# A change to a kernel

A Trainium2 kernel in raw Bass. Each change is traced through the code before it is run; then its result is given, and at the end why.

## The inputs

From the reference program:

~~~python
kernel_name = 'mk_gnn_ffn_d1_gnn_r8_8cf8da'
~~~

The reference program's inputs, by name, type and shape:

~~~text
x: float32 [12500, 256]
src: int32 [200000]
dst: int32 [200000]
L0_gnn_W0_self: float32 [256, 256]
L0_gnn_W0_neigh: float32 [256, 256]
L0_gnn_b0: float32 [256]
L0_gnn_W1_self: float32 [256, 256]
L0_gnn_W1_neigh: float32 [256, 256]
L0_gnn_b1: float32 [256]
L0_gnn_W2_self: float32 [256, 256]
L0_gnn_W2_neigh: float32 [256, 256]
L0_gnn_b2: float32 [256]
L0_ffn_attention_mask: float32 [8, 1, 1, 512]
L0_ffn_wr: float32 [256, 1]
L0_ffn_br: float32 [1]
L0_ffn_w1: float32 [256, 1024]
L0_ffn_b1: float32 [1024]
L0_ffn_w2: float32 [1024, 256]
L0_ffn_b2: float32 [256]
~~~

## The kernel

This version passes the check below. Parts that the changes do not touch are left out, as marked.

~~~python
from contextlib import ExitStack
import numpy as np
import concourse.bass as bass
from concourse import mybir
ALU = mybir.AluOpType
ACT = mybir.ActivationFunctionType
AX = mybir.AxisListType
F32 = mybir.dt.float32
BF16 = mybir.dt.bfloat16
I32 = mybir.dt.int32
P = 128
GROUP = 4
RING = 16
RING_BLOCKS = RING // GROUP
LN_EPS = 1e-5
LAYERS = 3
PEEL = 6
LAST_LOOPED = 96
BATCH = 4
FIN_BUFS = 18
DENSE = 4
CHUNKS_PER_BLOCK = 4
GROUP_NODES = 4
COUNT_COLS = 100
DENSE_AT = 6
COUNT_AT = 4
COUNT_LOOPED = 4
SLOT_GROUPS = 4
COUNT_RING = 4
def gnn_ffn_program(nc, x, src, dst, w_self, w_neigh, b_gnn, wr, br, w1, b1, w2, b2, out):
    N, D = x.shape
    E = src.shape[0]
    H = w1.shape[1]
    KD, KH = D // P, H // P
    NT = -(-N // P)
    TAIL_ROWS = N - (NT - 1) * P
    TILES = -(-E // P)
    TAIL_EDGES = E - (TILES - 1) * P
    BLOCKS = -(-TILES // GROUP)
    TURN_TILES = RING
    HALF_TILES = TURN_TILES // 2
    HALF_BLOCKS = HALF_TILES // GROUP
    PADDED = -(-TILES // TURN_TILES) * TURN_TILES
    PADDED_BLOCKS = PADDED // GROUP
    TURNS_PER_LAYER = PADDED // TURN_TILES
    FULL_TURNS = BLOCKS // RING_BLOCKS
    LAST_BLOCKS = BLOCKS - FULL_TURNS * RING_BLOCKS
    PAIRS = BLOCKS + NT - 1
    CHUNKS = -(-PADDED // P)
    WHOLE = TILES // P
    SELECTED = max(1, N // 2) - 1
    DIGIT = 3
    TRIALS = 2 ** DIGIT - 1
    ROUNDS = (6, 6)
    BATCHES = NT // BATCH + 1
    BLOCK_BITS = BLOCKS.bit_length()
    assert 3 * BLOCK_BITS < 31 and NT % 2 == 0
    assert NT == LAST_LOOPED + 2 and BATCHES % 4 == 1 and RING >= 4 * BATCH and PAIRS % RING_BLOCKS == 0 and FULL_TURNS == TURNS_PER_LAYER - 1
    FFN_ROUNDS = 6
    T0_MAX = FULL_TURNS - 1
    COUNT_GROUPS = DENSE * P // GROUP_NODES
    COUNT_TURNS = COUNT_GROUPS // 8
    COUNT_END = COUNT_AT + COUNT_GROUPS // SLOT_GROUPS
    DENSE_BLOCKS = -(-NT // CHUNKS_PER_BLOCK)
    LOOPED_BLOCKS = DENSE_BLOCKS - 1
    DENSE_LAST = DENSE_AT + LOOPED_BLOCKS
    DENSE_WINDOWS = DENSE_LAST + 1
    REJOINED = DENSE_WINDOWS + 2 * DENSE - 1
    CLEAN = REJOINED + 4
    COUNT_LOOPS = [(COUNT_LOOPED, COUNT_END, 2), (COUNT_END, LAST_LOOPED, 2)]
    assert SLOT_GROUPS == 4 and (COUNT_LOOPED - COUNT_AT) % 2 == 0 and COUNT_LOOPED % 2 == 0 and COUNT_LOOPED >= 4
    TILE_BITS = TILES.bit_length()
    DENSE_LOOPS = [(DENSE_AT, DENSE_LAST, 2), (CLEAN, LAST_LOOPED, 2)]
    LOAD_LOOPS = [(DENSE_AT, DENSE_LAST - 2, 2), (CLEAN, LAST_LOOPED, 2)]
    assert COUNT_COLS == DENSE_BLOCKS * CHUNKS_PER_BLOCK and GROUP_NODES * COUNT_COLS < 512 and DENSE % 4 == 0
    assert LOOPED_BLOCKS % 2 == 0 and CLEAN % 2 == 0 and COUNT_END % 2 == 0 and COUNT_END < LAST_LOOPED
    assert COUNT_GROUPS == P and (NT - 1) % CHUNKS_PER_BLOCK == 1
    assert ROUNDS[0] == FFN_ROUNDS
    FIN_BATCHES = LAST_LOOPED // BATCH
    assert LAST_LOOPED % BATCH == 0 and FIN_BATCHES <= 2 * FIN_BUFS
    assert KD == 2 and NT > LAST_LOOPED + 1 and TAIL_EDGES < P and PADDED_BLOCKS > BLOCKS
    def rows(n):
        return TAIL_ROWS if isinstance(n, int) and n == NT - 1 else P
    table = [nc.dram_tensor(f"table{l}", (N, D), F32).ap() for l in range(LAYERS)]
    idx_dram = nc.dram_tensor("idx_dram", (P, PADDED + TURN_TILES), I32).ap()
    counts_dram = nc.dram_tensor("counts_dram", (DENSE_BLOCKS, P, COUNT_TURNS, CHUNKS_PER_BLOCK * 32), F32).ap()
    yw_dram = nc.dram_tensor("yw_dram", (N, D), F32).ap()
    with ExitStack() as ctx:
        def sb(name, shape, dt=F32):
            return ctx.enter_context(nc.sbuf_tensor(name, shape, dt))
        def psum(name, shape):
            return ctx.enter_context(nc.psum_tensor(name, shape, F32))
        def sem(name):
            return ctx.enter_context(nc.semaphore(name))
# ... lines 95 to 110 left out
        DENSE_A = COUNT_TURNS * CHUNKS_PER_BLOCK * 32
        DENSE_T = CHUNKS_PER_BLOCK * D
# ... lines 113 to 122 left out
        def build_area(cols):
            used[0] += cols
            return dense[:, used[0] - cols:used[0]]
# ... lines 126 to 139 left out
        zeros = sb("zeros", [P, P], BF16)
        ones = sb("ones", [P, P + 2])
        ones_bf = ones[:].bitcast(BF16)
        xb = [sb(f"xb{p}", [P, D]) for p in range(2)]
        feat = [sb(f"feat{p}", [P, D]) for p in range(2)]
        x1 = [sb(f"x1_{p}", [P, D]) for p in range(2)]
        featT = [sb(f"featT{p}", [P, KD, P]) for p in range(2)]
        spare = sb("spare", [P, BATCH * D])
        flag, cand = (sb(name, [P, NT])[:] for name in ("flag", "cand"))
        rest = sb("rest", [P, D])
        hidT = [sb(f"hidT{p}", [P, KH, P]) for p in range(2)]
        w_gnn2 = hidT[0][:].rearrange("p k n -> p (k n)").rearrange("p (k n) -> p k n", k=KD)
        yw = [sb(f"yw{p}", [P, D]) for p in range(2)]
        stats4 = [sb(f"stats4_{p}", [P, BATCH, 6]) for p in range(2)]
        mv4 = [sb(f"mv4_{p}", [P, BATCH, 2]) for p in range(2)]
        sd4 = [sb(f"sd4_{p}", [P, BATCH]) for p in range(2)]
        rstd4 = [sb(f"rstd4_{p}", [P, BATCH]) for p in range(2)]
        shift4 = [sb(f"shift4_{p}", [P, BATCH]) for p in range(2)]
        stats = [sb(f"stats{p}", [P, 6]) for p in range(2)]
        mv = [sb(f"mv{p}", [P, 2]) for p in range(2)]
        sd = [sb(f"sd{p}", [P, 1]) for p in range(2)]
        rstd = [sb(f"rstd{p}", [P, 1]) for p in range(2)]
        eps = sb("eps", [P, 1])
        ends_count = sb("ends_count", [P, 1])[:]
        group_end = sb("group_end", [P, 1])[:]
        deg = sb("deg", [P, 1])
        inv_deg = sb("inv_deg", [P, NT])
        weight = sb("weight", [P, NT])
        fin = [area[:, k * BATCH * D:(k + 1) * BATCH * D].rearrange("p (b d) -> p b d", d=D)
               for area, bufs in ((dense[:], 6), (gath[:].rearrange("p r d -> p (r d)"), 4), (spare[:], 1), (dst_f[:], 1),
                                  (w1_sb.rearrange("p k n -> p (k n)"), 2), (w2_flat, 2),
                                  (hidT[0][:].rearrange("p k n -> p (k n)"), 1),
                                  (hidT[1][:].rearrange("p k n -> p (k n)"), 1))
               for k in range(bufs)]
        FIN_AFTER_SUMS, FIN_AFTER_FFN = 6, 12
        lower_nodes = bias[:, 0, 0:P]
        fin_tail = y32
        assert len(fin) == FIN_BUFS
        part, trial, gains = (stats4[0][:].rearrange("p b s -> p (b s)")[:, k * TRIALS:(k + 1) * TRIALS]
                              for k in range(3))
        sel = inv_deg
        tied_counts = stats4[1][:].rearrange("p b s -> p (b s)")[:, 0:1]
        agg = [psum(f"agg{p}", [P, 512]) for p in range(2)]
        tp = psum("tp", [P, KD, 256])
        hid = psum("hid", [P, 2, 512])
        y0 = psum("y0", [P, 512])
        lo0 = psum("lo0", [P, 512])
        count_ps = psum("count_ps", [P, 512])
        dense_banks = [None, (lo0[:], hid[:, 1, :]), (lo0[:], count_ps[:])]
        dense_ps = [banks and [t[:, h * D:(h + 1) * D] for t in banks for h in range(2)] for banks in dense_banks]
        window_ids = [None if bank is None else [bank[:, p * P:(p + 1) * P] for p in range(2)]
                      for bank in (hid[:, 0, :], count_ps[:], None)]
        yb = [y0[:], hid[:, 0, :]]
        def product_ps(phase, p):
            return y0[:] if phase == 1 else yb[p]
        zT = [hidT[p][:, 0:2 * KD, :] for p in range(2)]
        totals_ps = agg[0][:, 0:TRIALS]
        tied_ps = agg[1][0:NT, 0:1]
        earlier_ps = tp[:, 0, 0:NT]
        hT = hid[:, 1, 0:KD * P].rearrange("p (k n) -> p k n", k=KD)
        FREE_WINDOWS = 48
        at = [FREE_WINDOWS * D]
        def scratch(cols, dt=F32):
            a = resid[:].rearrange("p n d -> p (n d)")[:, at[0]:at[0] + cols]
            at[0] += cols
            return a if dt == F32 else a.bitcast(dt)
        last_dst = scratch(BLOCKS, I32)
        last_win = scratch(BLOCKS, I32)
        last_winf = scratch(BLOCKS)
        before = scratch(BLOCKS)
        edge_i = scratch(2 * CHUNKS * P, I32).rearrange("p (s c e) -> p s c e", s=2, e=P)
        edge_f = scratch(2 * CHUNKS * P).rearrange("p (s c e) -> p s c e", s=2, e=P)
        idx_all = scratch(CHUNKS * P, I32)
        win_cnt = scratch(1)
        win_block = scratch(NT + 2, I32).rearrange("p (j t) -> p j t", t=2)
        shifted = scratch(NT, I32).rearrange("p (t j) -> p t j", t=2)
        assert at[0] <= LAST_LOOPED * D
        consts = sem("consts")
        w_loaded = sem("w_loaded")
        edges_loaded = sem("edges_loaded")
        last_loaded = sem("last_loaded")
        prep = sem("prep")
        bcast_ready = sem("bcast_ready")
        ends_T = sem("ends_T")
        edge_T = sem("edge_T")
        edge_T_copied = sem("edge_T_copied")
        steps_ready = sem("steps_ready")
        idx_stored = sem("idx_stored")
        idx_loaded = [sem(f"idx_loaded{h}") for h in range(2)]
        ids_ready = sem("ids_ready")
        src_loaded = sem("src_loaded")
        src_split = sem("src_split")
        ends_bcast = sem("ends_bcast")
        ends_done = sem("ends_done")
        group_T = sem("group_T")
        groups_ready = sem("groups_ready")
        count_hots = sem("count_hots")
        count_used = sem("count_used")
        count_ready = sem("count_ready")
        count_copied = sem("count_copied")
        counts_stored = sem("counts_stored")
        counts_loaded = [sem(f"counts_loaded{p}") for p in range(2)]
# ... lines 242 to 250 left out
        onehot_ready = sem("onehot_ready")
# ... lines 252 to 286 left out
        gelu_ready = sem("gelu_ready")
# ... lines 288 to 308 left out
        N_CONSTS = 12
        N_WEIGHTS = 16 * (2 * (LAYERS - 1) + LAYERS + 4)
        def upto(phase, n):
            return n + ((phase - 1) * NT + 1)
        def turned(phase, n):
            return n + ((phase - 2) * NT + 1)
        def over_windows(eng, depth, loops, slot):
            at_slot = 0
            for part, (begin, end, unroll) in enumerate(loops):
                for w in range(at_slot, begin):
                    slot(w, w // 2, w % 2, None)
                with eng.Fori(0, (end - begin) // unroll) as i:
                    for j in range(unroll):
                        slot(i * unroll + (begin + j), i * (unroll // 2) + (begin + j) // 2, (begin + j) % 2,
                             (part, i, j))
                at_slot = end
            for w in range(at_slot, NT + depth):
                slot(w, w // 2, w % 2, None)
        def window_of(layer, n, part):
            if layer == 0 or not exists(n):
                return n
            if isinstance(n, int):
                if n < DENSE_WINDOWS:
                    return n + DENSE
                if n < REJOINED:
                    turn, other = divmod(n - DENSE_WINDOWS, 2)
                    return DENSE_WINDOWS + DENSE + turn if other else turn
                return n
            return n + DENSE if part[0] == 0 else n
        def gathered(layer, w):
            return layer == 0 or not isinstance(w, int) or w >= DENSE
        def sub_spans(eng, first, end, parts):
            shift = parts.bit_length() - 1
            cuts = [eng.snap((first * (parts - k) + end * k) >> shift) for k in range(1, parts)]
            return list(zip([first] + cuts, cuts + [end]))
        def pair_spans(eng, first, end, parts):
            shift = parts.bit_length() - 1
            cuts = [eng.snap((first * (parts - k) + end * k) >> shift) if k else first for k in range(parts)]
            cuts = [eng.snap(cut + ((cut + end) & 1)) for cut in cuts]
            return list(zip(cuts, cuts[1:] + [end]))
        def parity(w, p):
            return w % 2 if isinstance(w, int) else p
        def first_block(eng):
            return (eng.value_load(skipped[0:1, 0:1], min_val=0, max_val=T0_MAX),
                    eng.value_load(skipped[0:1, 1:2], min_val=1, max_val=FULL_TURNS))
        def exists(n):
            return not isinstance(n, int) or 0 <= n < NT
        def earlier(half, p, delay):
            return half - (delay - p + 1) // 2
        def col(n):
            return bass.ds(n, 1) if not isinstance(n, int) else slice(n, n + 1)
        def half_of(layer, half, part, w):
            if isinstance(w, int):
                return w // 2
            return half + DENSE // 2 if layer and part[0] == 0 else half
        def window_rows(t, n):
            return t[n * P:n * P + rows(n), :] if isinstance(n, int) else t[bass.ds(n * P, P), :]
        def pair_blocks(eng):
            found = []
            def first_last(w_half, p):
                if p == 0:
                    packed = eng.value_load(win_blocks[0:1, col(w_half)], min_val=0, max_val=2 ** (3 * BLOCK_BITS) - 1)
                    mask = 2 ** BLOCK_BITS - 1
                    found[:] = [eng.snap(value, min_val=0, max_val=BLOCKS - 1) for value in
                                (packed & mask, (packed >> BLOCK_BITS) & mask, packed >> (2 * BLOCK_BITS))]
                return found[p], found[p + 1]
            return first_last
        def count_slot(w, part):
            if isinstance(w, int):
                return w - COUNT_AT if COUNT_AT <= w < COUNT_LOOPED else None
            return part[1] * 2 + (COUNT_LOOPED - COUNT_AT + part[2]) if part[0] == 0 else None
        def groups_of(slot):
            return [slot * SLOT_GROUPS + k for k in range(SLOT_GROUPS)]
        def group_bounds(eng):
            ends = []
            def end_of(value):
                return eng.snap(value, min_val=0, max_val=TILES - 1)
            def bounds_of(slot, first):
                def packed(k):
                    return eng.value_load(group_pairs[0:1, col(slot * 2 + k)], min_val=0, max_val=2 ** (2 * TILE_BITS) - 1)
                if first:
                    ends[:] = [end_of(packed(0) >> TILE_BITS)]
                bounds = []
                for k in range(SLOT_GROUPS // 2):
                    here = packed(k + 1)
                    mid, end = end_of(here & (2 ** TILE_BITS - 1)), end_of(here >> TILE_BITS)
                    bounds += [(ends[0], mid), (mid, end)]
                    ends[:] = [end]
                return bounds
            return bounds_of
        def over_batches(eng, slot, first, last):
            if first == 0:
                for q in range(4):
                    slot(0, q)
                first = 1
            if last > first:
                with eng.Fori(first, min(last, BATCHES // 4)) as turn:
                    for q in range(4):
                        slot(turn, q)
            if last > BATCHES // 4:
                for q in range(4):
                    slot(BATCHES // 4, q)
        def batch(turn, q, delay):
            b = turn * 4 + (q - delay)
            return None if isinstance(b, int) and not 0 <= b < BATCHES else b
        def batch_windows(b):
            n = b * BATCH
            return range(n, NT) if isinstance(b, int) and b == BATCHES - 1 else [n + i for i in range(BATCH)]
        def batch_turn(turn, q, delay, scale):
            return turn * scale + (scale if q >= delay else 0)
        def window_span(t, n):
            return t[bass.ds(n * P, BATCH * P), :].rearrange("(b p) d -> p b d", p=P)
        block = ctx.enter_context(nc.Block())
        @block.sync
        def _(sp):
            def load_x(turn, q):
                b = batch(turn, q, 0)
                if b is None:
                    return
                if not isinstance(turn, int) or turn:
                    sp.wait_ge(x0_loaded[q], turn * 16)
                if isinstance(b, int) and b == BATCHES - 1:
# ... lines 431 to 480 left out
                def relay_turn(it, blocks):
                    for h in range(2):
                        for q in range(h * HALF_BLOCKS, (h + 1) * HALF_BLOCKS):
                            if q < blocks:
                                turns = FULL_TURNS + (q < LAST_BLOCKS)
                                sp.wait_ge(landed[q], it * (16 * GROUP) + landed_base[q < LAST_BLOCKS])
                            sp.sem_inc(rows_ready, 1)
                        sp.dma_start(idx_ring[:, h, :],
                                     idx_dram[:, bass.ds(it * TURN_TILES + (h + 2) * HALF_TILES, HALF_TILES)]
                                     ).then_inc(idx_loaded[h], 16)
# ... lines 491 to 536 left out
                def gather_turn(it, blocks):
                    for h in range(2):
                        pool.wait_ge(idx_loaded[h], it * 16 + idx_base)
                        for q in range(h * HALF_BLOCKS, min((h + 1) * HALF_BLOCKS, blocks)):
                            pool.wait_ge(slots_free, it * RING_BLOCKS + q + free_base)
                            pool.sem_inc(pool_turn, 1)
                            for j in range(q * GROUP, (q + 1) * GROUP):
                                i = j - h * HALF_TILES
                                g.indirect_dma_start(gath[:, j, 0:D], None, table[layer][:, :],
                                                     bass.IndirectOffsetOnAxis(ap=idx_ring[:, h, i:i + 1], axis=0)
                                                     ).then_inc(landed[q], 16)
# ... lines 548 to 555 left out
        def _(pe):
# ... lines 557 to 561 left out
            pe.wait_ge(prep, 3)
            mm(y0[:, 0:BLOCKS - 1], ones[0:1, 0:P], last_winf[0:1, 0:BLOCKS - 1], start=True, stop=True
               ).then_inc(bcast_ready, 1)
            pe.wait_ge(prep, 5)
# ... lines 566 to 573 left out
            def transposes(phase, n, p):
                pe.wait_ge(feat_ready, turned(phase, n))
                if phase == 2 and isinstance(n, int) and n == 0:
                    pe.wait_ge(zT_ready, NT)
                else:
                    pe.wait_ge(featT_ready, upto(phase, n - 1))
                r = rows(n)
                for k in range(KD):
                    last = nc.tensor.transpose(tp[:, k, 0:r], feat[p][0:r, k * P:(k + 1) * P], ident[0:r, 0:r])
                last.then_inc(tp_ready, 1)
            def layer_product(phase, n, p):
                pe.wait_ge(featT_ready, upto(phase, n))
                if phase == 1 and (not isinstance(n, int) or n):
                    pe.wait_ge(self_ready, n)
                elif phase > 1:
                    pe.wait_ge(self_ready, upto(phase, n - 2))
                r = rows(n)
                for k in range(KD):
                    w = w_gnn[:, k, phase, :] if phase < 2 else w_gnn2[:, k, :]
                    last = mm(product_ps(phase, p)[0:r, :], featT[p][:, k, 0:r], w, start=(k == 0), stop=(k == KD - 1))
                last.then_inc(mm_ready, 1)
            def transposes_z(n, p):
                pe.wait_ge(mean_ready, n + 1)
                pe.wait_ge(ln_copied, n + 1)
                if not isinstance(n, int) or n:
                    pe.wait_ge(zT_ready, n)
                r = rows(n)
                for k in range(KD):
                    for h, z in enumerate((feat[p], xb[p])):
                        last = nc.tensor.transpose(tp[:, h, k * P:k * P + r], z[0:r, k * P:(k + 1) * P],
                                                   ident[0:r, 0:r])
                last.then_inc(z_tp_ready, 1)
            def product0(n, p):
                pe.wait_ge(zT_ready, n + 1)
                if not isinstance(n, int) or n:
                    pe.wait_ge(featT_ready, n)
                r = rows(n)
                for m in range(KD):
                    for k in range(2 * KD):
                        h = k // KD
                        last = mm(hT[:, m, 0:r], w_gnn[:, k % KD, 0, h * D + m * P:h * D + (m + 1) * P],
                                  zT[p][:, k, 0:r], start=(k == 0), stop=(k == 2 * KD - 1))
                last.then_inc(hT_ready, 1)
            pe_blocks = pair_blocks(pe)
            def count_ends():
                pe.wait_ge(src_split, 1)
                sums = (TILES - 1 + 511) // 512
                for c in range(sums):
                    cols = min(512, TILES - 1 - c * 512)
                    if c:
                        pe.wait_ge(ends_done, c)
                    mm(count_ps[:, 0:cols], ident[:, P - 1:P].to_broadcast([P, P]), dst_f[:, c * 512:c * 512 + cols],
                       start=True, stop=True).then_inc(ends_bcast, 1)
                pe.wait_ge(ends_done, sums + 1)
                nc.tensor.transpose(count_ps[0:1, 0:P], ends_count, ident[:]).then_inc(group_T, 1)
            def count_group(g, bounds, halved):
                lo, end = bounds
                flags = dict(start=False, skip_group_check=True)
                def count_tile(t, stop):
                    slot = pe.snap((t + g) % COUNT_RING)
                    pe.wait_ge(count_hots, t + g + 1)
                    return mm(count_ps[:, 0:GROUP_NODES * COUNT_COLS], low_hots[:, bass.ds(slot, 1), :],
                              key_hots[:, bass.ds(slot, 1), :], stop=stop, **flags)
                def count_tiles(a, b):
                    with pe.If(a < b):
                        with pe.Fori(a, b) as t:
                            count_tile(t, False).then_inc(count_used, 1)
                def opened():
                    pe.wait_ge(count_copied, g + 2)
                    mm(count_ps[:, 0:1], zeros[:], ones_bf[:, 0:1], start=True, stop=False, skip_group_check=True)
                def closed(begin):
                    count_tiles(begin, end)
                    count_tile(end, True).then_inc(count_ready, 1)
                def whole():
                    opened()
                    closed(lo)
# ... lines 650 to 652 left out
                def first_half():
                    opened()
                    count_tiles(lo, mid)
                return [first_half, lambda: closed(mid)]
            def dense_block(layer, k, p, last_block=False):
# ... lines 658 to 664 left out
                for c in range(2 if last_block else CHUNKS_PER_BLOCK):
                    if c == CHUNKS_PER_BLOCK // 2:
                        yield
                    r = TAIL_ROWS if last_block and c == 1 else P
                    for w in range(DENSE):
                        ends = last_block and c == 1
                        last = mm(dense_ps[layer][w], counts[p][0:r, w * P:(w + 1) * P, c], node_rows[p][0:r, c, :],
                                  start=False, stop=ends, skip_group_check=True)
                last.then_inc(dense_done, 1)
            def dense_step(layer, s, p, part):
                if isinstance(s, int):
                    if s == DENSE_AT - 1:
                        for t in dense_banks[layer]:
                            mm(t[:, 0:1], zeros[:], ones_bf[:, 0:1], start=True, stop=False, skip_group_check=True)
                    elif s == DENSE_LAST:
                        yield from dense_block(layer, LOOPED_BLOCKS, 0, last_block=True)
                    elif DENSE_AT <= s < DENSE_LAST:
                        yield from dense_block(layer, s - DENSE_AT, (s - DENSE_AT) % 2)
                elif part[0] == 0:
                    yield from dense_block(layer, s - DENSE_AT, part[2])
            def aggregate(layer, n, half, p, part, between=()):
# ... lines 686 to 698 left out
                while parts < len(between) + 1:
                    parts *= 2
                if layer == 2 and (not isinstance(n, int) or n >= 2):
                    pe.wait_ge(o_ready, n - 1)
                elif layer == 2:
                    pe.wait_ge(feat_ready, turned(2, NT - 2 + n))
                elif layer == 1 and (not isinstance(n, int) or n >= 2):
                    pe.wait_ge(feat_ready, turned(2, n - 2))
                elif layer == 1:
                    pe.wait_ge(mean_ready, NT - 2 + n + 1)
                elif not isinstance(n, int) or n >= 2:
                    pe.wait_ge(mean_ready, n - 1)
                cols = D + 1 if layer == 0 else D
# ... lines 712 to 714 left out
                def block_products(b, slot, last_block=False):
                    base = pe.snap((b % RING_BLOCKS) * GROUP)
                    pe.wait_ge(onehot_ready, b + w + pe_base[layer][0])
                    pe.wait_ge(rows_ready, b + pe_base[layer][1])
                    for j in range(GROUP):
                        tile_rows = gath[:, bass.ds(base, GROUP), :][:, j:j + 1, 0:cols]
                        flags = ends if last_block and j == GROUP - 1 else free
                        last = mm(agg[p][:, 0:cols], onehot[:, slot * GROUP + j, :], tile_rows, start=False, **flags)
                    return last
# ... lines 724 to 740 left out
            pe_base = [(1, 1)] + [[pe.snap(pe_left * (RING_BLOCKS * layer) + (layer * (blocks - RING_BLOCKS * FULL_TURNS) + 1))
                                   for blocks in (PAIRS - DENSE, PADDED_BLOCKS)] for layer in range(1, LAYERS)]
            pe_groups = group_bounds(pe)
            def slot_layer0(w, half, p, part):
# ... lines 745 to 752 left out
                if isinstance(w, int) and w == COUNT_AT - 2:
                    pieces = [count_ends]
                elif slot is not None:
                    halved = isinstance(w, int) and w == COUNT_AT
                    steps = [count_group(g, b, halved) for g, b in
                             zip(groups_of(slot), pe_groups(slot, w == COUNT_AT if part is None else part[2] == 0))]
                    opening, *pieces = [piece for pair in steps for piece in pair]
                    opening()
# ... lines 761 to 778 left out
            def ffn_up(n, p):
                pe.wait_ge(featT_ready, upto(3, n))
                if not isinstance(n, int) or n:
                    pe.wait_ge(gelu_ready, n)
                r = rows(n)
                for j in range(KH):
                    for k in range(KD):
                        last = mm(hid[:, j // 4, (j % 4) * P:(j % 4) * P + r], w1_sb[:, k, j * P:(j + 1) * P],
                                  featT[p][:, k, 0:r], start=(k == 0), stop=(k == KD - 1))
                last.then_inc(f1_ready, 1)
            def ffn_down(n, p):
                pe.wait_ge(gelu_ready, n + 1)
                if not isinstance(n, int) or n:
                    pe.wait_ge(yw_ready, n)
                r = rows(n)
                for j in range(KH):
                    last = mm(y0[0:r, 0:D], hidT[p][:, j, 0:r], w2_sb[:, j, :], start=(j == 0), stop=(j == KH - 1))
                last.then_inc(y_ready, 1)
            pe.wait_ge(w1_loaded, 32)
            pe.wait_ge(self_ready, upto(2, NT - 1))
            def slot_ffn(w, half, p, part):
                def up():
                    if exists(w - 3):
                        ffn_up(w - 3, 1 - p)
# ... lines 803 to 817 left out
            def total(i):
                pe.wait_ge(part_ready, i + 1)
                mm(totals_ps, ones[:, 0:P], part, start=True, stop=True).then_inc(total_ready, 1)
# ... lines 821 to 843 left out
        def _(dve):
# ... lines 845 to 853 left out
            def statistics(turn, q):
                b, p = batch(turn, q, 0), q % 2
                if b is None:
                    return
                done = turn * 4 + (q + 1)
# ... lines 859 to 869 left out
            def normalise4(turn, q):
                b, p = batch(turn, q, 1), 1 - q % 2
                if b is None:
                    return
                done = turn * 4 + q
                dve.wait_ge(sd4_ready, done)
                cols = len(batch_windows(b))
                if not isinstance(b, int) or b >= 2:
                    dve.wait_ge(ln_ready, turn * 4 + (q - 2))
                v.reciprocal(rstd4[p][:, 0:cols], sd4[p][:, 0:cols]).then_inc(rstd4_ready, 1)
# ... lines 880 to 883 left out
            def slot_phase0(turn, q):
                statistics(turn, q)
                normalise4(turn, q)
            PREP_TURN = 1
# ... lines 888 to 894 left out
            dve.wait_ge(bcast_ready, 1)
            v.tensor_scalar(before[:, 0:BLOCKS - 1], y0[:, 0:BLOCKS - 1], iota_col[:, 0:1], None,
                            ALU.is_le).then_inc(prep, 1)
            dve.wait_ge(prep, 4)
# ... lines 899 to 906 left out
            def copy_chunk(c, at_c, cols):
                dve.wait_ge(edge_T, c * 2 + 1)
                v.tensor_copy(idx_all[:, bass.ds(at_c, cols)], yb[0][:, 0:cols]).then_inc(edge_T_copied, 1)
                dve.wait_ge(edge_T, c * 2 + 2)
                v.tensor_copy(dst_f[:, bass.ds(at_c, cols)], yb[1][:, 0:cols]).then_inc(edge_T_copied, 1)
# ... lines 912 to 923 left out
            v.tensor_tensor(shifted[0:1, 0, :], shifted[0:1, 0, :], shifted[0:1, 1, :],
                            ALU.bitwise_or).then_inc(prep, 1)
            dve.wait_ge(prep, 12)
            v.tensor_tensor(win_blocks[0:1, :], shifted[0:1, 0, :], win_block[0:1, 0:half, 0],
                            ALU.bitwise_or).then_inc(prep, 1)
            RING_BITS = RING_BLOCKS.bit_length() - 1
            v.tensor_scalar(skipped[0:1, 0:1], win_block[0:1, DENSE // 2, 0:1], RING_BITS, None,
                            ALU.arith_shift_right).then_inc(prep, 1)
            dve.wait_ge(prep, 14)
            v.tensor_scalar(skipped[0:1, 0:1], skipped[0:1, 0:1], T0_MAX, None, ALU.min).then_inc(prep, 1)
            dve.wait_ge(prep, 15)
            v.tensor_scalar(skipped[0:1, 1:2], skipped[0:1, 0:1], -1, FULL_TURNS, ALU.mult, ALU.add).then_inc(prep, 1)
            dve.wait_ge(prep, 16)
            dve.sem_inc(steps_ready, 1)
            dve_t0, dve_left = first_block(dve)
            dve_base = [3] + [dve.snap(dve_left * (RING_BLOCKS * layer) + (RING_BLOCKS * layer + 3))
                              for layer in range(1, LAYERS)]
            v.memset(resid[:, LAST_LOOPED:NT, :], 0.0).then_inc(pad_ready, 1)
            dve.wait_ge(pad_ready, 1)
            over_batches(dve, slot_phase0, PREP_TURN, BATCHES)
            dve.wait_ge(w_loaded, N_WEIGHTS)
            dve.wait_ge(ln_ready, BATCHES)
            def x_stats(phase, n, half, p, src_tile):
                v.bn_stats(stats[p][0:rows(n), :], src_tile).then_inc(stats_ready, 1)
                dve.wait_ge(stats_ready, n + 1)
                dve.sem_inc(dve_turn, 1)
                v.bn_aggr(mv[p][0:rows(n), :], stats[p][0:rows(n), :]).then_inc(mv_ready, 1)
            def normalise(phase, n, p, src_tile):
                r = rows(n)
                at_n = n + 1
                dve.wait_ge(sd_ready, at_n)
                v.reciprocal(rstd[p][0:r, :], sd[p][0:r, :]).then_inc(rstd_ready, 1)
                dve.wait_ge(rstd_ready, at_n)
                dve.wait_ge(tp_ready, turned(phase, n - 2))
                v.tensor_scalar(feat[p][0:r, :], src_tile, mv[p][0:r, 0:1], rstd[p][0:r, 0:1],
                                ALU.subtract, ALU.mult).then_inc(feat_ready, 1)
            def self_part(phase, n, p, part):
                r, w = rows(n), window_of(phase - 1, n, part)
                dve.wait_ge(mm_ready, upto(phase, n))
                dve.wait_ge(y_copied, upto(phase, n))
                v.tensor_tensor(resid[0:r, col(w), :], product_ps(phase, p)[0:r, D:2 * D], bias[0:r, phase - 1, :],
                                ALU.add).then_inc(self_ready, 1)
            dve_blocks = pair_blocks(dve)
            def onehots(layer, n, half, p, part, between=()):
                w = window_of(layer, n, part)
                if not gathered(layer, w):
                    return
                first, shared = dve_blocks(half_of(layer, half, part, w), parity(w, p))
                if layer and isinstance(n, int) and n == 0:
                    first = dve.snap(dve_t0 * RING_BLOCKS)
                ids = window_ids[layer] and window_ids[layer][p]
                if ids is not None:
                    v.tensor_scalar(ids, iota_row[:], window_base[:, col(w)], None, ALU.add).then_inc(ids_ready, 1)
                    dve.wait_ge(ids_ready, w + ((NT - DENSE) * layer + 1))
                    dve.sem_inc(dve_turn, 1)
                def block_onehots(b, slot, looped=False):
                    tiles = nc.s_assert_within(
                        dve.snap(b * GROUP), 0, (BLOCKS - 1) * GROUP,
                        skip_runtime_bounds_check_because="blocks are counted from the sorted edges, below BLOCKS")
                    if looped:
                        dve.wait_ge(slots_free, b + dve_base[layer])
                        dve.sem_inc(dve_turn, 1)
                    hots = onehot[:, slot * GROUP:(slot + 1) * GROUP, :]
                    if ids is not None:
                        v.tensor_tensor(hots, ids.unsqueeze(1).to_broadcast([P, GROUP, P]),
                                        dst_f[:, bass.ds(tiles, GROUP)].unsqueeze(2).to_broadcast([P, GROUP, P]),
                                        ALU.is_equal).then_inc(onehot_ready, 1)
                        return
                    for j in range(GROUP):
                        last = v.tensor_scalar(hots[:, j, :], iota_row[:],
                                               window_base[:, col(w)], dst_f[:, bass.ds(tiles, GROUP)][:, j:j + 1],
                                               ALU.add, ALU.is_equal)
                    last.then_inc(onehot_ready, 1)
                spans = pair_spans(dve, first, shared, len(between) + 1)
                with dve.If(first < spans[0][0]):
                    block_onehots(first, 2 + p)
                for k, (begin, end) in enumerate(spans):
                    if k:
                        between[k - 1]()
                    with dve.If(begin < end):
                        with dve.Fori(begin, end, 2) as b:
                            for slot in range(2):
                                block_onehots(b + slot, slot, looped=True)
                block_onehots(shared, 4 + p)
            def mean_done(n, p):
                r = rows(n)
                dve.wait_ge(agg_ready, n + 1)
                v.tensor_scalar(deg[0:r, :], agg[p][0:r, D:D + 1], 1.0, None, ALU.max).then_inc(deg_ready, 1)
                dve.wait_ge(deg_ready, n + 1)
                v.reciprocal(inv_deg[0:r, col(n)], deg[0:r, :]).then_inc(inv_ready, 1)
                dve.wait_ge(inv_ready, n + 1)
                if not isinstance(n, int) or n >= 2:
                    dve.wait_ge(z_tp_ready, n - 1)
                v.tensor_scalar(feat[p][0:r, :], agg[p][0:r, 0:D], inv_deg[0:r, col(n)], None, ALU.mult
                                ).then_inc(mean_ready, 1)
            def aggregate_done(layer, n, p, part):
                r, w = rows(n), window_of(layer, n, part)
                dve.wait_ge(agg_ready, n + (layer * NT + 1))
                o = feat[p] if layer < 2 else rest
                if layer == 1 and (not isinstance(n, int) or n >= 2):
                    dve.wait_ge(tp_ready, turned(2, n - 2))
                elif layer == 1:
                    dve.wait_ge(z_tp_ready, NT)
                sums = agg[p][0:r, 0:D] if gathered(layer, w) else dense_ps[layer][w][0:r, :]
                v.scalar_tensor_tensor(out=o[0:r, :], in0=sums, scalar=inv_deg[0:r, col(w)], in1=resid[0:r, col(w), :],
                                       op0=ALU.mult, op1=ALU.add).then_inc(feat_ready if layer < 2 else o_ready, 1)
            dve_groups = group_bounds(dve)
            def split_sources():
# ... lines 1032 to 1048 left out
                for c in range(sums):
                    cols = min(512, TILES - 1 - c * 512)
                    dve.wait_ge(ends_bcast, c + 1)
                    v.tensor_scalar(ends_before[:, c * 512:c * 512 + cols], count_ps[:, 0:cols], group_end, None,
                                    ALU.is_lt).then_inc(ends_done, 1)
                dve.wait_ge(ends_done, sums)
                v.tensor_reduce(ends_count, ends_before[:, 0:TILES - 1], AX.X, ALU.add).then_inc(ends_done, 1)
                dve.wait_ge(group_T, 1)
                v.tensor_copy(group_tiles[0:1, :, :].rearrange("p g t -> p (g t)"), count_ps[0:1, 0:COUNT_GROUPS]
                              ).then_inc(groups_ready, 1)
                dve.wait_ge(groups_ready, 8)
# ... lines 1060 to 1068 left out
                def tile_onehots(t):
                    slot = dve.snap((t + g) % COUNT_RING)
                    tile = nc.s_assert_within(
                        dve.snap(t), 0, TILES - 1,
                        skip_runtime_bounds_check_because="tiles are counted from the sorted edges, below TILES")
                    dve.wait_ge(count_used, t + 2)
                    dve.sem_inc(dve_turn, 1)
                    v.tensor_scalar(low_hots[:, bass.ds(slot, 1), :], iota_row[:].unsqueeze(1),
                                    src_low[:, bass.ds(tile, 1)], None, ALU.is_equal)
                    v.tensor_scalar(key_hots[:, bass.ds(slot, 1), :], iota_keys.unsqueeze(1),
                                    group_base[:, col(g)], src_key[:, bass.ds(tile, 1)],
                                    ALU.add, ALU.is_equal).then_inc(count_hots, 1)
                def rest_onehots(begin):
                    with dve.Fori(begin, end + 1) as t:
                        tile_onehots(t)
                def whole():
                    dve.wait_ge(count_copied, g + 1)
                    dve.sem_inc(dve_turn, 1)
                    rest_onehots(lo)
# ... lines 1088 to 1090 left out
                def first_half():
                    dve.wait_ge(count_copied, g + 1)
                    dve.sem_inc(dve_turn, 1)
                    with dve.If(lo < mid):
                        with dve.Fori(lo, mid) as t:
                            tile_onehots(t)
                return [first_half, lambda: rest_onehots(mid)]
            def slot_layer0(w, half, p, part):
                pieces = []
                slot = count_slot(w, part)
                if isinstance(w, int) and w == COUNT_AT - 2:
                    pieces = [split_sources]
                elif slot is not None:
                    halved = isinstance(w, int) and w == COUNT_AT
                    steps = [count_onehots(g, b, halved) for g, b in
                             zip(groups_of(slot), dve_groups(slot, w == COUNT_AT if part is None else part[2] == 0))]
                    opening, *pieces = [piece for pair in steps for piece in pair]
                    opening()
# ... lines 1109 to 1117 left out
            def slot_layer1(w, half, p, part):
                if exists(w):
                    onehots(1, w, half, p, part)
                if exists(w - 1):
                    aggregate_done(1, w - 1, 1 - p, part)
                if exists(w - 3):
                    self_part(2, w - 3, 1 - p, part)
            over_windows(dve, 3, DENSE_LOOPS, slot_layer1)
            dve.wait_ge(self_ready, NT * 2)
            def ffn_result(n, half, p, part=None):
                r, w = rows(n), window_of(2, n, part)
                dve.wait_ge(y_ready, n + 1)
                if not isinstance(n, int) or n >= 2:
                    dve.wait_ge(yw_stored[p], half * 16)
                v.tensor_tensor(yw[p][0:r, :], y0[0:r, 0:D], b2_sb[0:r, :], ALU.add).then_inc(ysum_ready, 1)
                dve.wait_ge(weight_ready, n + 1)
                dve.wait_ge(ysum_ready, n + 1)
                v.tensor_scalar(yw[p][0:r, :], yw[p][0:r, :], weight[0:r, col(w)], None,
                                ALU.mult).then_inc(yw_ready, 1)
            def slot_ffn(w, half, p, part):
                if exists(w):
                    onehots(2, w, half, p, part)
                if exists(w - 1):
                    n, q = w - 1, 1 - p
                    r, wn = rows(n), window_of(2, w - 1, part)
                    if not isinstance(n, int) or n:
                        dve.wait_ge(route_ready, n)
                    if not isinstance(n, int) or n >= 2:
                        dve.wait_ge(base_ready, n - 1)
                    aggregate_done(2, n, q, part)
# ... lines 1148 to 1172 left out
            def link(ins, base=0):
                count[0] += 1
                ins.then_inc(sel_step, 1)
                dve.wait_ge(sel_step, base + count[0])
# ... lines 1177 to 1192 left out
            def total_of(done):
                v.tensor_reduce(part[:, 0:1], flag, AX.X, ALU.add).then_inc(part_ready, 1)
                dve.wait_ge(total_ready, done + 1)
            def search(rounds, beside=None):
# ... lines 1197 to 1199 left out
                PER_ROUND = 6
                def one_round(i, base):
                    link(v.tensor_scalar(trial, iota_row[:, 1:TRIALS + 1], step, thr, ALU.mult, ALU.add), base)
                    link(v.tensor_tensor(flags, cand.unsqueeze(1).to_broadcast([P, TRIALS, NT]),
                                         trial.unsqueeze(2).to_broadcast([P, TRIALS, NT]), ALU.is_ge), base)
                    v.tensor_reduce(part, flags, AX.X, ALU.add).then_inc(part_ready, 1)
                    dve.wait_ge(total_ready, i + (done + 1))
                    link(v.tensor_scalar(gains, totals_ps, wanted, step, ALU.is_ge, ALU.mult), base)
                    link(v.tensor_reduce(gain, gains, AX.X, ALU.add), base)
                    link(v.tensor_tensor(thr, thr, gain, ALU.add), base)
                    link(v.tensor_scalar(step, step, 1.0 / 2 ** DIGIT, None, ALU.mult), base)
# ... lines 1211 to 1264 left out
        def _(act):
            a = nc.scalar
            act.wait_ge(consts, N_CONSTS)
            def std_dev(phase, n, p):
                r = rows(n)
                act.wait_ge(mv_ready, n + 1)
                a.activation(sd[p][0:r, :], mv[p][0:r, 1:2], ACT.Sqrt, bias=eps[0:r, 0:1]).then_inc(sd_ready, 1)
            def copy_transposed(phase, n, p):
                r = rows(n)
                act.wait_ge(tp_ready, turned(phase, n))
                if phase == 3 and (not isinstance(n, int) or n >= 2):
                    act.wait_ge(y_ready, n - 1)
                elif phase == 3:
                    act.wait_ge(mm_ready, NT * 2)
                else:
                    act.wait_ge(mm_ready, upto(phase, n - 2))
                func = ACT.Relu if phase == 2 else ACT.Copy
                a.activation(featT[p][:, :, 0:r], tp[:, :, 0:r], func).then_inc(featT_ready, 1)
            def copy_product(phase, n, half, p):
                r = rows(n)
                act.wait_ge(mm_ready, upto(phase, n))
                if phase > 1 or not isinstance(n, int) or n >= 2:
                    act.wait_ge(stored[p], half * 16 + 16 * (phase - 1) * (NT // 2))
                a.copy(y32[p][0:r, :], product_ps(phase, p)[0:r, 0:D]).then_inc(y_copied, 1)
            def store_rows(phase, n, p, part):
                r, w = rows(n), window_of(phase - 1, n, part)
                act.wait_ge(y_copied, upto(phase, n))
                act.dma_start(window_rows(table[phase], w), y32[p][0:r, :]).then_inc(stored[p], 16)
            def copy_counts(j):
                def one(g):
                    act.wait_ge(count_ready, g + 1)
                    act.sem_inc(act_turn, 1)
                    a.copy(stage[:, :, j * GROUP_NODES:(j + 1) * GROUP_NODES, :].rearrange("p k n c -> p n k c"),
                           count_ps[:, 0:GROUP_NODES * COUNT_COLS].rearrange(
                               "p (n k c) -> p n k c", n=GROUP_NODES, c=CHUNKS_PER_BLOCK)).then_inc(count_copied, 1)
                return one
            def store_counts(turn):
                act.wait_ge(count_copied, turn * 8 + 10)
                act.dma_start(counts_dram[:, :, bass.ds(turn, 1), :].rearrange("c l o x -> l (c o) x"),
                              stage.rearrange("p k n c -> p k (n c)")).then_inc(counts_stored, 16)
# ... lines 1305 to 1323 left out
            def load_step(layer, s, part):
                if isinstance(s, int):
                    k = s - (DENSE_AT - 1)
                    if 0 <= k <= LOOPED_BLOCKS:
                        load_dense(layer, k, k % 2, k == LOOPED_BLOCKS)
                elif part[0] == 0:
                    load_dense(layer, s - (DENSE_AT - 1), (part[2] + 1) % 2)
            def slot_phase0(turn, q):
                b, p = batch(turn, q, 0), q % 2
                if b is not None:
                    cols = len(batch_windows(b))
                    act.wait_ge(mv4_ready, turn * 4 + (q + 1))
                    a.activation(sd4[p][:, 0:cols], mv4[p][:, 0:cols, 1], ACT.Sqrt, bias=eps[:, 0:1]
                                 ).then_inc(sd4_ready, 1)
                b = batch(turn, q, 1)
                if b is not None:
                    cols, k, p = len(batch_windows(b)), (q - 1) % 4, 1 - q % 2
                    act.wait_ge(shift4_ready, turn * 4 + q)
# ... lines 1342 to 1354 left out
            def copy_rows(n, p):
                if not isinstance(n, int) or n >= 2:
                    act.wait_ge(z_tp_ready, n - 1)
                a.copy(xb[p][0:rows(n), :], resid[0:rows(n), col(n), :].rearrange("p n d -> p (n d)")
                       ).then_inc(ln_copied, 1)
            def copy_zT(n, p):
                r = rows(n)
                act.wait_ge(z_tp_ready, n + 1)
                if not isinstance(n, int) or n >= 2:
                    act.wait_ge(hT_ready, n - 1)
                a.copy(zT[p][:, :, 0:r], tp[:].rearrange("p h (k n) -> p (h k) n", n=P)[:, :, 0:r]
                       ).then_inc(zT_ready, 1)
            def relu0(n, p):
                r = rows(n)
                act.wait_ge(hT_ready, n + 1)
                if not isinstance(n, int) or n >= 2:
                    act.wait_ge(mm_ready, upto(1, n - 2))
                for m in range(KD):
                    last = a.activation(featT[p][:, m, 0:r], hT[:, m, 0:r], ACT.Relu, bias=bias0[:, m:m + 1])
                last.then_inc(featT_ready, 1)
            def slot_layer0(w, half, p, part):
# ... lines 1376 to 1383 left out
                slot = count_slot(w, part)
                if slot is not None:
                    odd = (w - COUNT_AT) % 2 if isinstance(w, int) else part[2]
                    turn = slot // 2 if isinstance(w, int) else part[1] + (COUNT_LOOPED - COUNT_AT) // 2
# ... lines 1388 to 1391 left out
                if exists(w - 4):
                    store_rows(1, w - 4, p, part)
                if slot is not None and odd:
                    store_counts(turn)
            act.sem_inc(counts_stored, 16)
# ... lines 1397 to 1407 left out
            def slot_layer1(w, half, p, part):
                load_step(1, w, part)
                if exists(w - 2):
                    copy_transposed(2, w - 2, p)
                if exists(w - 3):
                    copy_product(2, w - 3, earlier(half, p, 3), 1 - p)
                    store_rows(2, w - 3, 1 - p, part)
            over_windows(act, 3, LOAD_LOOPS, slot_layer1)
            def gelu(n, p):
                r = rows(n)
                act.wait_ge(f1_ready, n + 1)
                if not isinstance(n, int) or n >= 2:
                    act.wait_ge(y_ready, n - 1)
                for j in range(KH):
                    last = a.activation(hidT[p][:, j, 0:r], hid[:, j // 4, (j % 4) * P:(j % 4) * P + r],
                                        ACT.Gelu_apprx_tanh, bias=b1_sb[:, j:j + 1])
                last.then_inc(gelu_ready, 1)
# ... lines 1425 to 1427 left out
            def slot_ffn(w, half, p, part):
                load_step(2, w, part)
                if exists(w):
                    if not isinstance(w, int) or w >= 2:
                        act.wait_ge(x1_ready, w - 1)
                    act.dma_start(xb[p][0:rows(w), :], window_rows(x, window_of(2, w, part))).then_inc(x_loaded[p], 16)
# ... lines 1434 to 1451 left out
def kernel(x, src, dst, L0_gnn_W0_self, L0_gnn_W0_neigh, L0_gnn_b0, L0_gnn_W1_self, L0_gnn_W1_neigh, L0_gnn_b1,
# ... lines 1453 to 1458 left out
    def give(name, a):
        a = np.ascontiguousarray(a)
        arrays[name] = a
        return nc.dram_tensor(name, a.shape, mybir.dt.from_np(a.dtype), kind="ExternalInput").ap()
    out = nc.dram_tensor("out", x.shape, F32, kind="ExternalOutput").ap()
# ... lines 1464 to 1473 left out
~~~

## The check

Each version is built for the chip and then run in the instruction-level simulator with its race detector on. The run must end, and the outputs must be finite and agree with the reference within bounds. A version can fail by a data race, a semaphore race, a deadlock, NaN or inf, wrong values, a read of memory that it has not written, or a refusal by the build. The simulator fills memory that was never written with NaN and refuses most reads of bytes that still belong to an earlier tile.

## Change 1, to the kernel above

~~~diff
--- before.py
+++ after.py
@@ -187,8 +187,8 @@
         count_ps = psum("count_ps", [P, 512])
         dense_banks = [None, (lo0[:], hid[:, 1, :]), (lo0[:], count_ps[:])]
         dense_ps = [banks and [t[:, h * D:(h + 1) * D] for t in banks for h in range(2)] for banks in dense_banks]
-        window_ids = [None if bank is None else [bank[:, p * P:(p + 1) * P] for p in range(2)]
-                      for bank in (hid[:, 0, :], count_ps[:], None)]
+        window_ids = [[bank[:, p * P:(p + 1) * P] for p in range(2)]
+                      for bank in (hid[:, 0, :], count_ps[:], count_ps[:])]
         yb = [y0[:], hid[:, 0, :]]
         def product_ps(phase, p):
             return y0[:] if phase == 1 else yb[p]
@@ -971,10 +971,10 @@
                 first, shared = dve_blocks(half_of(layer, half, part, w), parity(w, p))
                 if layer and isinstance(n, int) and n == 0:
                     first = dve.snap(dve_t0 * RING_BLOCKS)
-                ids = window_ids[layer] and window_ids[layer][p]
+                ids = window_ids[layer][p] if layer < 2 or (part and part[0] == 1) else None
                 if ids is not None:
                     v.tensor_scalar(ids, iota_row[:], window_base[:, col(w)], None, ALU.add).then_inc(ids_ready, 1)
-                    dve.wait_ge(ids_ready, w + ((NT - DENSE) * layer + 1))
+                    dve.wait_ge(ids_ready, w + ((NT - DENSE) * layer + 1 if layer < 2 else 2 * NT - DENSE + 1 - CLEAN))
                     dve.sem_inc(dve_turn, 1)
                 def block_onehots(b, slot, looped=False):
                     tiles = nc.s_assert_within(
~~~

### Trace

1. Hunk 1: `window_ids` loses its `None` case. Layer 2 gets two [P, P] fp32 slices of `count_ps`, columns 0:128 and 128:256. Layers 0 and 1 keep `hid[:, 0, :]` and `count_ps`.
   Hunk 2: `ids` is set for layers 0 and 1 always, and for layer 2 only when `part[0] == 1`. The `ids_ready` wait gets a layer-2 offset. It touches `count_ps`, `ids_ready`, `dve_turn`, and the choice of instruction form in `block_onehots`.

2. Constants. `COUNT_COLS` = 100 gives `DENSE_BLOCKS` = 25 and NT = 98. `LOOPED_BLOCKS` = 24, `DENSE_LAST` = 30, `DENSE_WINDOWS` = 31, `REJOINED` = 31 + 8 - 1 = 38, `CLEAN` = 42. In `DENSE_LOOPS`, part 1 runs windows 42 to 95, 54 trips. Straight-line slots carry `part` None, so the condition short-circuits to None there, and part 0 gives None too. The layer-2 call of `over_windows` on this engine is left out; `window_of` uses `part[0] == 0` for the dense loop, which matches the same list.

3. Do the waits match the increments? Layer 0 increments once per window, 98 in all; its waits are w + 1. Layer 1 returns early for windows 0 to 3, leaving 94, so the total is 192. Its order is n = 0..30 to w = 4..34, then 35, 36, 37 at n = 32, 34, 36, then 38..97. The first wait is 4 + 95 = 99, the last 97 + 95 = 192. Layer 2's offset is 196 - 4 + 1 - 42 = 151. First trip w = 42: wait 193, after increment 193. Middle w = 70: wait 221, and 192 + 29 = 221. Last w = 95: wait 246, and 192 + 54 = 246. Exact on each trip, and only this engine increments it in printed lines. No early pass and no hang.

4. Does `count_ps` still hold live dense sums at window 42? `dense_banks[2]` is `(lo0[:], count_ps[:])`, so dense windows 2 and 3 lie in `count_ps` columns 0:256 and 256:512. `window_of` sends n = 35 to window 2 and n = 37 to window 3. `aggregate_done(2, w - 1, ...)` reads them in slots 36 and 38. The first `ids` write comes in slot 42, after slot 41's `agg_ready` wait for n = 40; PE reaches that aggregate only after `o_ready` 39, so those sums are already consumed. Had the condition included slots 0 to 38, window 2's sums would have been overwritten; the `part[0] == 1` guard excludes that.

5. Can TensorE write that bank at the same time? The Trainium skill's PSUM page makes two engines on one bank and quadrant a collision, so this needs an order. Layer 2's last dense write is at `s == DENSE_LAST`, 30. VectorE in slot 41 has passed `agg_ready` for n = 40 (`n + (layer * NT + 1)`), from a matmul issued after it, and the skill's TensorE page says matmuls complete in program order. After that the printed PE work uses `agg`, `tp`, `hid` and `y0`: `ffn_up` writes `hid`, `ffn_down` writes `y0`. None names `count_ps`.

6. Can ScalarE read it? `copy_counts` reads `count_ps` only in layer 0, ending before `COUNT_END` = 36 of that layer. `gelu` reads `hid`, `copy_transposed` reads `tp`. Parts of PE, ACT and DVE `slot_ffn` are left out and cannot be checked. The search uses `agg` for `totals_ps` and `tied_ps` and `tp` for `earlier_ps`.

7. Is the new read ordered after its write? `v.tensor_scalar(ids, ...)` increments `ids_ready`, then `dve.wait_ge(ids_ready, ...)` passes only at that count, before any `block_onehots`. The `If`, the `Fori` and the final `shared` block all follow it. Window 44 overwrites the slice window 42 read, on the same FIFO engine; p alternates, and window 43's aggregate wait on `agg_ready` for n = 42 implies that `onehot_ready` from window 42's last read had already fired. The overwrite is ordered.

8. Operands. `ids` is written as fp32 into PSUM, a 4-byte dtype. `tensor_tensor` takes one PSUM input and `dst_f` from SBUF, within the one-PSUM-input limit. The bank starts at partition 0. Output is the same `hots` [P, 4, 128].

9. Do values and handshakes change? The old form computes (iota + base) == dst per tile; the new one stores iota + base in fp32 and compares the same operands. `onehot_ready` rises by one per block in both forms, so PE's `b + w + pe_base` holds. `slots_free` waits are untouched. The extra `dve_turn` increments meet no printed wait, and that count already depends on data-driven loops. `dst_f` is also a `fin` buffer, but it was read over these windows before the change too, so its lifetime is not extended.

10. Weighing. The riskiest access is the `ids` write into `count_ps` at window 42. It is closed by `aggregate_done` in slots 36 and 38 and by `agg_ready` for ordering after PE's dense block. The semaphore offset is exact. The remaining doubt is an unseen user of `count_ps` in the left-out `slot_ffn` lines. The forecast is a pass.

Verdict before the run: it passes the check (chance of passing: 88 in 100).

### Result

The version passed the check. It also gave the right result on a Trainium2 chip.

## Why change 1 passed

A near version failed with a data race:

~~~text
PsumBankConflict: PSUM bank conflict (core 0): PE WRITE(y0) and the earlier DVE READ(y0) both use PSUM bank 5, partitions 0-31, and nothing orders them: the earlier instruction is DVE instruction #2953 and engine PE is only synchronized with DVE instructions through #2946.
Prior Instruction I-20702 : DVE TensorTensor out=[dt.float32@onehot_set:[[3072, 128], [1, 512]]] in=[dt.float32@y0_set+256:[[512, 128], [0, 4], [1, 128]], dt.float32@dst_f_set:R[DVE_tmp_20707][[1568, 128], [1, 4], [0, 128]]] op=AluOpType.is_equal  update:S[onehot_ready]++1
[cut]
~~~

From that version to this one:

~~~diff
--- before.py
+++ after.py
@@ -188,6 +188,6 @@
         dense_banks = [None, (lo0[:], hid[:, 1, :]), (lo0[:], count_ps[:])]
         dense_ps = [banks and [t[:, h * D:(h + 1) * D] for t in banks for h in range(2)] for banks in dense_banks]
-        window_ids = [None if bank is None else [bank[:, p * P:(p + 1) * P] for p in range(2)]
-                      for bank in (hid[:, 0, :], count_ps[:], y0[:, D:2 * D])]
+        window_ids = [[bank[:, p * P:(p + 1) * P] for p in range(2)]
+                      for bank in (hid[:, 0, :], count_ps[:], count_ps[:])]
         yb = [y0[:], hid[:, 0, :]]
         def product_ps(phase, p):
@@ -972,8 +972,8 @@
                 if layer and isinstance(n, int) and n == 0:
                     first = dve.snap(dve_t0 * RING_BLOCKS)
-                ids = window_ids[layer] and window_ids[layer][p]
+                ids = window_ids[layer][p] if layer < 2 or (part and part[0] == 1) else None
                 if ids is not None:
                     v.tensor_scalar(ids, iota_row[:], window_base[:, col(w)], None, ALU.add).then_inc(ids_ready, 1)
-                    dve.wait_ge(ids_ready, w + ((NT - DENSE) * layer + 1))
+                    dve.wait_ge(ids_ready, w + ((NT - DENSE) * layer + 1 if layer < 2 else 2 * NT - DENSE + 1 - CLEAN))
                     dve.sem_inc(dve_turn, 1)
                 def block_onehots(b, slot, looped=False):
~~~

The code keeps this right by choosing both the bank and the windows. The rule comes from the Trainium skill's PSUM page, and the message enforces it: two engines must not touch one bank in one quadrant unless ordered.

The near version put layer 2's ids in `y0[:, D:2 * D]`. `ffn_down` writes `y0[0:r, 0:D]`: disjoint columns, same bank. It waits on `gelu_ready` and `yw_ready`, which cover none of the later one-hot reads. The message names a PE WRITE(y0) against DVE `is_equal` #2953 reading `y0_set+256`, with PE synchronized only through #2946. `ffn_down` is the likely writer, since the PE instruction is not printed.

This version uses `count_ps`, which no printed PE line writes in layer 2 after the dense block. The easiest place to break is then the dense sums of windows 2 and 3, kept there by `dense_banks[2]` and read at slots 36 and 38. The guard `part and part[0] == 1` starts the ids at slot 42. By then slot 41's `agg_ready` wait for n = 40 has passed. PE reaches that aggregate only after `o_ready` 39, so those reads and PE's dense writes are complete. A version with `count_ps` but without the guard was not run.

The trace in hindsight. The forecast was right. Step 5 decided it: after the dense block `ffn_down` writes `y0` and "None names `count_ps`". Step 4 adds the guard against live sums.

One slip, in step 2: "windows 42 to 95, 54 trips". `Fori(0, (end - begin) // unroll)` makes 54 // 2 = 27 trips over 54 windows. Step 3's semaphore values recount: offset 196 - 4 + 1 - 42 = 151, waits 193, 221 and 246 against 192 + 1, + 29 and + 54.

Steps 2, 5, 6 and 10 leaned on left-out lines: the layer-2 `over_windows` call and parts of `slot_ffn`. For this check the simulator pass settles the doubt about an unseen conflicting user of `count_ps`; on the chip, the stated result is a correct output.

To carry over. When a temporary moves into a PSUM bank, list every other engine's use of the whole bank, disjoint columns included, and find the wait that orders each one. If the bank is free for only part of a phase, recount the semaphore offset from the first window that uses it.
